# A change to a kernel

A Trainium2 kernel in Tile for eight cores. Each change is traced through the code before it is run; then its result is given, and at the end why.

## The inputs

From the reference program:

~~~python
kernel_name = 'mk_recurrent_d1_jaxref_r4_57a778'
~~~

The reference program's inputs, by name, type and shape, before any split over the cores:

~~~text
L0_attn_x: bfloat16 [16, 512, 256]
L0_attn_ln0_w: bfloat16 [256]
L0_attn_ln0_b: bfloat16 [256]
L0_attn_ln1_w: bfloat16 [256]
L0_attn_ln1_b: bfloat16 [256]
L0_attn_ln2_w: bfloat16 [256]
L0_attn_ln2_b: bfloat16 [256]
L0_attn_time_decay: bfloat16 [256]
L0_attn_time_first: bfloat16 [256]
L0_attn_tmk: bfloat16 [256]
L0_attn_tmv: bfloat16 [256]
L0_attn_tmr: bfloat16 [256]
L0_attn_Wk: bfloat16 [256, 256]
L0_attn_Wv: bfloat16 [256, 256]
L0_attn_Wr: bfloat16 [256, 256]
L0_attn_Wo: bfloat16 [256, 256]
L0_attn_cmk: bfloat16 [256]
L0_attn_cmr: bfloat16 [256]
L0_attn_Wfk: bfloat16 [1024, 256]
L0_attn_Wfr: bfloat16 [256, 256]
L0_attn_Wfv: bfloat16 [256, 1024]
L0_ffn_Wg: bfloat16 [256, 8]
L0_ffn_W1: bfloat16 [8, 256, 512]
L0_ffn_W2: bfloat16 [8, 512, 256]
~~~

## The kernel

This version passes the check below.

~~~python
import concourse.bass as bass
import concourse.tile as tile
from concourse import mybir
from concourse.masks import make_identity
from concourse.kernels.custom_comms.mesh import tile_mesh_allgather_device, tile_mesh_alltoall_device
F32 = mybir.dt.float32
BF = mybir.dt.bfloat16
I32 = mybir.dt.int32
A = mybir.AluOpType
ACT = mybir.ActivationFunctionType
AX = mybir.AxisListType
ET = mybir.EngineType
GROUPS = [list(range(8))]
EPS = 1e-5
CAP = 192
HC = CAP // 2
PENALTY = 5.0
BONUS = 8.0
VA = ["ln1_w", "ln1_b", "tmk", "tmv", "tmr", "time_decay", "time_first"]
VB = ["ln2_w", "ln2_b", "cmk", "cmr"]
class Op:
    __slots__ = ("eng", "deps", "users", "tab", "lat", "rank", "tens", "npend", "ready", "hot", "tail", "fin", "path")
class Ten:
    def __init__(self, make, cls=None):
        self.make, self.cls, self.t, self.left, self.live = make, cls, None, 0, False
    def __call__(self):
        if self.t is None:
            self.t = self.make()
        return self.t
    def __getitem__(self, k):
        return self()[k]
class Plan:
    HOP = {"P": 0.2, "A": 0.2, "D": 0.12, "G": 0.15, "S": 0.0}
    def __init__(self, slots):
        self.ops, self.wr, self.rd, self.slots = [], {}, {}, slots
        self.hot, self.bonus = False, 0.0
    def op(self, eng, cost=None, fn=None, r=(), w=(), lat=0.0, tab=None, tail=0.0, at=None):
        o = Op()
        o.eng = eng if isinstance(eng, dict) else {eng: (cost, fn)}
        o.tab, o.lat, o.tail, o.ready, o.users = tab, lat, tail, at or 0.0, []
        deps = {}
        for k in r:
            for q in self.wr.get(k, ()):
                deps[q] = None
        for k in w:
            for q in self.rd.get(k, ()):
                deps[q] = None
            if k in r:
                self.wr[k] = []
                self.rd[k] = []
        for k in r:
            if k not in w:
                self.rd.setdefault(k, []).append(o)
        for k in w:
            self.wr.setdefault(k, []).append(o)
        deps.pop(o, None)
        o.deps = list(deps)
        for q in o.deps:
            q.users.append(o)
        o.tens = []
        for k in list(r) + list(w):
            if isinstance(k, Ten) and k.cls and k not in o.tens:
                o.tens.append(k)
                k.left += 1
        o.hot, o.fin, o.rank = self.hot, None, self.bonus
        self.ops.append(o)
        return o
    def issue(self, penalty, tab0):
        ops = self.ops
        for o in reversed(ops):
            c = min(v[0] for v in o.eng.values())
            o.path = o.tail + c + o.lat + max((u.path for u in o.users), default=0.0) + 0.1
            o.rank += o.path
            o.npend = len(o.deps)
        free = {k: 0.0 for k in "PADGS"}
        cur, t = tab0, 0.0
        pend = [o for o in ops if o.npend == 0]
        slots = dict(self.slots)
        done, events, order = 0, [], []
        import heapq
        n = 0
        hots = [o for o in ops if o.hot]
        def est(h, depth):
            a = max(h.ready, t)
            for q in h.deps:
                if q.fin is None:
                    if depth > 2:
                        return 1e9
                    f = est(q, depth + 1) + min(v[0] for v in q.eng.values())
                else:
                    f = q.fin
                a = max(a, f + q.lat + 0.15)
            return a
        while done < len(ops):
            progress = True
            while progress:
                progress = False
                for e in "PADGS":
                    if free[e] > t + 1e-9:
                        continue
                    best, bs = None, -1e9
                    soon = min([est(h, 0) for h in hots if h.fin is None and e in h.eng] + [1e9])
                    for o in pend:
                        if e not in o.eng or o.ready > t + 1e-9:
                            continue
                        need = {}
                        for x in o.tens:
                            if not x.live:
                                need[x.cls] = need.get(x.cls, 0) + 1
                        if any(slots[c] < k for c, k in need.items()):
                            continue
                        c = o.eng[e][0]
                        if not o.hot and soon < t + c - 0.2:
                            continue
                        if len(o.eng) > 1:
                            other = [k for k in o.eng if k != e][0]
                            q = sum(p.eng[other][0] for p in pend if other in p.eng and p.rank > o.rank and p.ready <= t + 1e-9)
                            if max(free[other] - t, 0.0) + q + o.eng[other][0] < c:
                                continue
                        s = o.rank
                        if e == "A" and o.tab and o.tab != cur:
                            s -= penalty
                        if s > bs:
                            best, bs = o, s
                    if best is None:
                        continue
                    o = best
                    pend.remove(o)
                    c, fn = o.eng[e]
                    for x in o.tens:
                        if not x.live:
                            x.live = True
                            slots[x.cls] -= 1
                    if e == "A" and o.tab and o.tab != cur:
                        cur = o.tab
                        order.append(("tab", cur))
                        c += 1.3
                    free[e] = t + c
                    o.fin = t + c
                    heapq.heappush(events, (t + c, n, e, o))
                    n += 1
                    order.append((t, e, fn))
                    progress = True
            future = [o.ready for o in pend if o.ready > t + 1e-9]
            nt = min([events[0][0]] if events else [1e9])
            nt = min([nt] + future)
            assert nt < 1e8, "stuck"
            t = nt
            while events and events[0][0] <= t + 1e-9:
                _, _, e, o = heapq.heappop(events)
                done += 1
                for x in o.tens:
                    x.left -= 1
                    if x.left == 0:
                        slots[x.cls] += 1
                for u in o.users:
                    u.npend -= 1
                    hop = self.HOP[e] if (len(u.eng) > 1 or e not in u.eng) else 0.06
                    u.ready = max(u.ready, t + o.lat + hop)
                    if u.npend == 0:
                        pend.append(u)
        return order
def input_shard_spec():
    return {"L0_attn_x": (("core_a", "core_b", "hbm"), None, None)}
def kernel(tc: tile.TileContext, ins: dict, outs: list) -> None:
    nc = tc.nc
    T, S = nc.tensor, nc.scalar
    V, G = nc.vector, nc.gpsimd
    out = outs[0]
    x_d = ins["L0_attn_x"][:].flatten_outer_dims()
    zbuf = nc.dram_tensor("zslots", [8 * CAP, 256], BF)
    ybuf = nc.dram_tensor("yslots", [8 * CAP, 256], BF)
    with tc.tile_pool(name="cst", bufs=1) as cst, tc.tile_pool(name="big", bufs=1) as big, \
            tc.tile_pool(name="wk", bufs=2) as wk, tc.tile_pool(name="sm", bufs=1) as sm, \
            tc.tile_pool(name="ps", bufs=2, space=bass.MemoryType.PSUM) as ps, \
            tc.tile_pool(name="pm", bufs=3, space=bass.MemoryType.PSUM) as pm, tc.tile_pool(name="po_", bufs=2, space=bass.MemoryType.PSUM) as po_, \
            tc.tile_pool(name="pq", bufs=1, space=bass.MemoryType.PSUM) as pq:
        S.preload_act_table_set("natural_log_exp_and_others")
        x_sb = big.tile([128, 8, 256], BF, name="x_sb")
        xv = x_d.rearrange("(i p) c -> p i c", p=128)
        nc.sync.dma_start(out=x_sb[:, 0:4, :], in_=xv[:, 0:4, :])
        nc.sync.dma_start(out=x_sb[:, 4:8, :], in_=xv[:, 4:8, :])
        ident = cst.tile([128, 128], BF, name="ident")
        make_identity(nc, ident[:])
        wg = cst.tile([128, 2, 8], BF, name="wg")
        vrA = cst.tile([14, 128], BF, name="vrA")
        vrB = cst.tile([8, 128], BF, name="vrB")
        for i, n in enumerate(VA[:4]):
            nc.scalar.dma_start(out=vrA[2 * i:2 * i + 2, :], in_=ins["L0_attn_" + n][:].rearrange("(h p) -> h p", p=128))
        nc.sync.dma_start(out=wg[:], in_=ins["L0_ffn_Wg"][:].rearrange("(h p) e -> p h e", p=128))
        l0 = cst.tile([128, 512], BF, name="l0")
        for i, n in enumerate(VA[4:]):
            nc.sync.dma_start(out=vrA[8 + 2 * i:10 + 2 * i, :], in_=ins["L0_attn_" + n][:].rearrange("(h p) -> h p", p=128))
        nc.sync.dma_start(out=l0[:, 0:256], in_=ins["L0_attn_ln0_w"][:].rearrange("(o c) -> o c", o=1).broadcast_to([128, 256]))
        nc.sync.dma_start(out=l0[:, 256:512], in_=ins["L0_attn_ln0_b"][:].rearrange("(o c) -> o c", o=1).broadcast_to([128, 256]))
        nat = {}
        late = []
        for n in ["Wk", "Wv", "Wr", "Wo", "Wfr"]:
            nat[n] = cst.tile([128, 2, 256], BF, name="nat" + n)
            d_ = nc.sync.dma_start(out=nat[n][:], in_=ins["L0_attn_" + n][:].rearrange("(h p) c -> p h c", p=128))
            if n in ("Wo", "Wfr"):
                late.append(d_)
        natfk = big.tile([128, 8, 256], BF, name="zs")
        late.append(nc.sync.dma_start(out=natfk[:], in_=ins["L0_attn_Wfk"][:].rearrange("(h p) c -> p h c", p=128)))
        natfv = big.tile([128, 2, 1024], BF, name="ys")
        late.append(nc.sync.dma_start(out=natfv[:], in_=ins["L0_attn_Wfv"][:].rearrange("(h p) c -> p h c", p=128)))
        zero = cst.tile([128, 256], BF, name="zero")
        V.memset(zero[:], 0.0)
        late.append(nc.sync.dma_start(out=zbuf[:].rearrange("(p i) c -> p i c", p=128), in_=zero[:].unsqueeze(1).broadcast_to([128, 8 * CAP // 128, 256])))
        w1 = cst.tile([128, 16, 512], BF, name="w1")
        w2 = cst.tile([128, 32, 256], BF, name="w2")
        ones_bf = cst.tile([128, 128], BF, name="ones_bf")
        V.memset(ones_bf[:], 1.0)
        c40 = cst.tile([128, 1], F32, name="c40")
        V.memset(c40[:], 40.0)
        mhalf = cst.tile([128, 8], F32, name="mhalf")
        V.memset(mhalf[:], -0.5)
        exps = cst.tile([128, 8], F32, name="exps")
        for j in range(8):
            V.memset(exps[:, j:j + 1], 2.0 ** (-28 + 4 * j) if j < 7 else 4.0)
        steps = cst.tile([128, 10], F32, name="steps")
        for r_ in range(10):
            V.memset(steps[:, r_:r_ + 1], 8.0 ** -r_)
        idf = cst.tile([128, 128], F32, name="idf")
        make_identity(nc, idf[:])
        iot = cst.tile([128, 8], F32, name="iot")
        G.iota(iot[:], [[1, 8]], base=0, channel_multiplier=0, allow_small_or_imprecise_dtypes=True)
        gm = cst.tile([128, 8], F32, name="gm")
        G.memset(gm[:], 1.0)
        G.affine_select(gm[:], gm[:], [[-16, 8]], A.is_ge, 0.0, base=0, channel_multiplier=1)
        G.affine_select(gm[:], gm[:], [[16, 8]], A.is_ge, 0.0, base=15, channel_multiplier=-1)
        for i, n in enumerate(VB):
            G.dma_start(out=vrB[2 * i:2 * i + 2, :], in_=ins["L0_attn_" + n][:].rearrange("(h p) -> h p", p=128))
        srep = big.tile([128, 8, 8, 16], F32, name="kf1")
        G.tensor_copy(srep[:], idf[:].rearrange("p (j s) -> p s j", s=8).unsqueeze(2).broadcast_to([128, 8, 8, 16]))
        hT = big.tile([128, 2, 2, 514], BF, name="hTa")
        G.memset(hT[:, :, :, 0:2], 0.0)
        h2T = big.tile([128, 2, 2, 514], BF, name="hTb")
        G.memset(h2T[:, :, :, 0:2], 0.0)
        utri = cst.tile([128, 128], BF, name="utri")
        G.memset(utri[:], 1.0)
        G.affine_select(utri[:], utri[:], [[1, 128]], A.is_gt, 0.0, base=0, channel_multiplier=-1)
        hotp = cst.tile([128, 8, 18], BF, name="hotp")
        G.memset(hotp[:], 0.0)
        hot = hotp[:, :, 9:17]
        y = big.tile([128, 8, 256], BF, name="y")
        pps, aas, bbs = [], [], []
        for k in range(2):
            pps.append(cst.tile([128, 513], F32, name="pp%d" % k))
            aas.append(cst.tile([128, 514], BF, name="aa%d" % k))
            bbs.append(cst.tile([128, 514], BF, name="bb%d" % k))
            G.memset(pps[k][:, 0:1], -1e38)
            G.memset(aas[k][:, 0:1], 0.0)
            G.memset(bbs[k][:, 0:1], 0.0)
        B3 = [128, 8, 8]
        pl = Plan({"tp": 2, "mm": 3, "po": 2, "sr": 1, "t1": 1, "t2": 1, "hn": 2, "vsb": 2, "rc": 2, "H": 2, "mxx": 2, "mnn": 2, "ea": 2, "eb": 2, "er": 2, "Bv": 2, "den": 2, "num": 2, "gl": 2, "t": 2})
        op = pl.op
        def small(shape, name, dt=F32):
            return cst.tile(shape, dt, name=name)
        def ten(pool, shape, dt, name):
            return Ten(lambda: pool.tile(shape, dt, name=name), name)
        def arrive(key, at):
            op("S", 0.0, lambda: None, w=[key], at=at)
        for k_, at in (("x0", 3.2), ("x1", 4.5), ("wg", 5.0), ("vrA", 7.0), ("l0", 7.5), ("Wk", 8.3), ("Wv", 8.7), ("Wr", 9.1), ("vrB", 9.0),
                       ("const", 6.0), ("Wo", 16.0), ("Wfr", 16.5), ("Wfk", 18.0), ("Wfv", 20.0), ("w1", 30.0), ("w2", 36.0)):
            arrive(k_, at)
        mean, var, r, r0 = [small([128, 8], n) for n in ("mean", "var", "r", "r0")]
        pl.hot = True
        xT = big.tile([128, 2, 1024], BF, name="xT")
        def tposes(pt, src, n, off):
            for i in range(n):
                T.transpose(pt[:, off + i * 128:off + (i + 1) * 128], src(i), ident[:])
        for ch in range(2):
            pt = ten(ps, [128, 1024], BF, "tp")
            for hx in range(2):
                op("P", 0.43, lambda pt=pt, ch=ch, hx=hx: tposes(pt, lambda i: x_sb[:, 4 * hx + i, ch * 128:(ch + 1) * 128], 4, hx * 512), r=["x%d" % hx], w=[pt])
            op("A", 0.9, lambda pt=pt, ch=ch: S.copy(xT[:, ch, :], pt[:]), r=[pt], w=["xT"])
        def stats(src, lo_, n, mean_, var_, key, res, tag):
            st = small([128, n, 6], "st" + tag)
            for i in range(n):
                op("D", 0.335, lambda i=i: V.bn_stats(st[:, i, :], src[:, lo_ + i, :]), r=[key(i)], w=[(tag, "st")])
            me, mo = st[:, :, 1], st[:, :, 4]
            t = small([128, n], "stt" + tag)
            def f1():
                V.tensor_tensor(t[:], me, mo, A.subtract)
                V.tensor_tensor(var_, st[:, :, 2], st[:, :, 5], A.add)
                V.tensor_tensor(mean_, me, mo, A.add)
                V.tensor_tensor(t[:], t[:], t[:], A.mult)
                V.tensor_scalar(var_, var_, 1.0 / 256.0, EPS, A.mult, A.add)
                V.tensor_scalar(mean_, mean_, 0.5, None, A.mult)
                V.scalar_tensor_tensor(var_, t[:], 0.25, var_, A.mult, A.add)
            op("D", 0.6, f1, r=[(tag, "st")], w=res)
        stats(x_sb, 0, 8, mean[:], var[:], lambda i: "x%d" % (i // 4), ["mean", "var"], "x")
        def rsq_ops(dst, v, kin, kout, tag):
            op("A", 0.1, lambda: S.activation(dst, v, ACT.Ln), r=[kin], w=[(tag, "ln")], tab="exp")
            op("A", 0.1, lambda: S.activation(dst, dst, ACT.Exp, scale=-0.5), r=[(tag, "ln")], w=[kout], tab="exp")
        rsq_ops(r[:], var[:], "var", "r", "rx")
        plg = ten(po_, [128, 9, 8], F32, "po")
        def f():
            for ch in range(2):
                T.matmul(plg[:, 8, :], ones_bf[:], wg[:, ch, :], start=ch == 0, stop=ch == 1)
        op("P", 0.1, f, r=["wg"], w=[plg])
        def f():
            for i in range(8):
                for ch in range(2):
                    T.matmul(plg[:, i, :], xT[:, ch, i * 128:(i + 1) * 128], wg[:, ch, :], start=ch == 0, stop=ch == 1)
        op("P", 0.5, f, r=["wg", "xT"], w=[plg])
        cs, v2, mx, se, nmr = [small([128, 8], n) for n in ("cs", "v2", "mx", "se", "nmr")]
        lg = small(B3, "lg")
        pe = small([128, 8, 8], "pe")
        op("D", 0.08, lambda: V.tensor_copy(cs[:], plg[:, 8, :]), r=[plg], w=["cs"])
        op("D", 0.14, lambda: V.tensor_tensor(lg[:], mean[:].unsqueeze(2).broadcast_to(B3), cs[:].unsqueeze(1).broadcast_to(B3), A.mult), r=["mean", "cs"], w=["lg"])
        op("D", 0.14, lambda: V.tensor_tensor(lg[:], plg[:, 0:8, :], lg[:], A.subtract), r=[plg, "lg"], w=["lg"])
        op("D", 0.14, lambda: V.tensor_tensor(lg[:], lg[:], r[:].unsqueeze(2).broadcast_to(B3), A.mult), r=["lg", "r"], w=["lg"])
        op("D", 0.14, lambda: V.reduce_max(mx[:], lg[:], AX.X), r=["lg"], w=["mx"])
        op("D", 0.14, lambda: V.tensor_tensor(lg[:], lg[:], mx[:].unsqueeze(2).broadcast_to(B3), A.subtract), r=["lg", "mx"], w=["lg"])
        op("A", 0.15, lambda: S.activation(lg[:], lg[:], ACT.Exp), r=["lg"], w=["lg"], tab="exp")
        op("D", 0.14, lambda: V.reduce_sum(se[:], lg[:], AX.X), r=["lg"], w=["se"])
        op("D", 0.12, lambda: V.reciprocal(se[:], se[:]), r=["se"], w=["se"])
        op("D", 0.14, lambda: V.tensor_tensor(pe[:].rearrange("p e i -> p i e"), lg[:], se[:].unsqueeze(2).broadcast_to(B3), A.mult), r=["lg", "se"], w=["pe"])
        vals = small([128, 8, 8], "vals")
        op("G", 0.1, lambda: tile_mesh_alltoall_device(tc, vals[:], pe[:], replica_groups=GROUPS), r=["pe"], w=["vals"], lat=1.3)
        pl.hot = False
        def f():
            V.tensor_scalar(v2[:], var[:], -EPS, None, A.add)
            V.tensor_tensor(v2[:], v2[:], r[:], A.mult)
            V.tensor_tensor(v2[:], v2[:], r[:], A.mult)
            V.tensor_scalar(v2[:], v2[:], EPS, None, A.add)
        op("D", 0.5, f, r=["var", "r"], w=["v2"])
        rsq_ops(r0[:], v2[:], "v2", "r0a", "r0x")
        op("D", 0.08, lambda: V.tensor_tensor(r0[:], r0[:], r[:], A.mult), r=["r0a", "r"], w=["r0"])
        op("D", 0.08, lambda: V.scalar_tensor_tensor(nmr[:], mean[:], -1.0, r[:], A.mult, A.mult), r=["mean", "r"], w=["nmr"])
        vc, om = small([128, 22], "vc"), small([128, 22], "om")
        for key, vr_, lo_, n in (("vA", vrA, 0, 14), ("vB", vrB, 14, 8)):
            pv = ten(po_, [128, n], BF, "po")
            op("P", 0.1, lambda pv=pv, vr_=vr_, n=n: T.transpose(pv[:], vr_[:], ident[0:n, 0:n]), r=["vr" + key[1]], w=[pv])
            op("D", 0.1, lambda pv=pv, lo_=lo_, n=n: V.tensor_copy(vc[:, lo_:lo_ + n], pv[:]), r=[pv], w=[key])
            op("D", 0.1, lambda lo_=lo_, n=n: V.tensor_scalar(om[:, lo_:lo_ + n], vc[:, lo_:lo_ + n], -1.0, 1.0, A.mult, A.add), r=[key], w=["o" + key])
        col = {n: [vc[:, 2 * i + h:2 * i + h + 1] for h in range(2)] for i, n in enumerate(VA + VB)}
        ocol = {n: [om[:, 2 * i + h:2 * i + h + 1] for h in range(2)] for i, n in enumerate(VA + VB)}
        dec = small([128, 4], "dec")
        op("A", 0.1, lambda: S.activation(dec[:, 0:2], vc[:, 10:12], ACT.Exp), r=["vA"], w=["dec0"], tab="exp")
        op("D", 0.08, lambda: V.tensor_scalar(dec[:, 2:4], dec[:, 0:2], -1.0, None, A.mult), r=["dec0"], w=["dec"])
        wcol = [dec[:, 2 + h:3 + h] for h in range(2)]
        ucol = col["time_first"]
        ebase, iod, t8, t8b = [small([128, 8], n) for n in ("ebase", "iod", "t8", "t8b")]
        gidx, thr0 = small([128, 1], "gidx"), small([128, 1], "thr0")
        def f():
            V.tensor_scalar(t8[:], iot[:], 1.0, None, A.add)
            V.tensor_tensor(t8b[:], exps[:], gm[:], A.mult)
            V.tensor_tensor(t8[:], t8[:], gm[:], A.mult)
            V.reduce_sum(thr0[:], t8b[:], AX.X)
            V.reduce_sum(gidx[:], t8[:], AX.X)
            V.tensor_scalar(ebase[:], iot[:], float(CAP), None, A.mult)
            V.tensor_scalar(iod[:], iot[:], -1.0, 8.0, A.mult, A.add)
        op("D", 0.7, f, r=["const"], w=["const2"])
        z = big.tile([128, 8, 256], BF, name="z")
        x0 = big.tile([128, 8, 256], BF, name="x0")
        def ln_T(src, b, wn, bn, dst, keyin, keyout, tag, pool_rsq):
            m, v, rr = [small([128, 4], n + tag) for n in ("m1", "v1", "r1")]
            stats(src, 4 * b, 4, m[:], v[:], lambda i: (keyin, b, i // 2), [(tag, "m"), (tag, "v")], tag)
            if pool_rsq:
                op("G", 1.0, lambda: G.tensor_tensor(rr[:], v[:], mhalf[:, 0:4], A.pow), r=[(tag, "v")], w=[(tag, "r")])
            else:
                rsq_ops(rr[:], v[:], (tag, "v"), (tag, "r"), tag + "q")
            h = ten(wk, [128, 4, 256], BF, "hn")
            for i in range(4):
                op("D", 0.256, lambda i=i: V.tensor_scalar(h[:, i, :], src[:, 4 * b + i, :], m[:, i:i + 1], rr[:, i:i + 1], A.subtract, A.mult), r=[(tag, "m"), (tag, "r"), (keyin, b, i // 2)], w=[h])
            pt = ten(ps, [128, 2, 512], BF, "tp")
            for ch in range(2):
                def f(ch=ch):
                    for i in range(4):
                        T.transpose(pt[:, ch, i * 128:(i + 1) * 128], h[:, i, ch * 128:(ch + 1) * 128], ident[:])
                op("P", 0.35, f, r=[h], w=[pt])
                op("A", 0.66, lambda ch=ch: S.activation(dst[:, ch, b, 2:514], pt[:, ch, :], ACT.Identity, bias=col[bn][ch], scale=col[wn][ch]), r=[pt, "vB" if wn == "ln2_w" else "vA"], w=[(keyout, b, ch), (keyout, b)])
        for b in range(2):
            zz = ten(wk, [128, 4, 256], BF, "hn")
            for i in range(4):
                ti = 4 * b + i
                op("D", 0.256, lambda zz=zz, i=i, ti=ti: V.tensor_scalar(zz[:, i, :], x_sb[:, ti, :], mean[:, ti:ti + 1], r0[:, ti:ti + 1], A.subtract, A.mult), r=["mean", "r0"], w=[zz])
            for hx in range(2):
                op("D", 0.335, lambda zz=zz, hx=hx: V.tensor_tensor(zz[:, 2 * hx:2 * hx + 2], zz[:, 2 * hx:2 * hx + 2], l0[:, 0:256].unsqueeze(1).broadcast_to([128, 2, 256]), A.mult), r=[zz, "l0"], w=[("zz", b, hx), zz])
                def addb(E, zz=zz, hx=hx, b=b):
                    E.tensor_tensor(x0[:, 4 * b + 2 * hx:4 * b + 2 * hx + 2, :], zz[:, 2 * hx:2 * hx + 2], l0[:, 256:512].unsqueeze(1).broadcast_to([128, 2, 256]), A.add)
                op({"D": (0.335, lambda f=addb: f(V)), "G": (1.1, lambda f=addb: f(G))}, r=[("zz", b, hx), "l0", zz], w=[("x0", b, hx)])
            ln_T(x0, b, "ln1_w", "ln1_b", hT, "x0", "hT", "a%d" % b, False)
        for i in range(8):
            op("A", 0.45, lambda i=i: S.activation(z[:, i, :], x_sb[:, i, :], ACT.Identity, bias=nmr[:, i:i + 1], scale=r[:, i:i + 1]), r=["nmr", "r"], w=["z"])
        def wTp(n):
            pt = ten(ps, [128, 2, 256], BF, "tp")
            def f():
                for ch in range(2):
                    for oh in range(2):
                        T.transpose(pt[:, ch, oh * 128:(oh + 1) * 128], nat[n][:, oh, ch * 128:(ch + 1) * 128], ident[:])
            op("P", 0.4, f, r=[n], w=[pt])
            return pt
        def wT(n, mixer, vk):
            pt = wTp(n)
            res = cst.tile([128, 2, 2, 256], BF, name="T" + n)
            for ch in range(2):
                for k, c_ in ((0, col), (1, ocol)):
                    op({"A": (0.36, lambda k=k, ch=ch, c_=c_: S.mul(res[:, k, ch, :], pt[:, ch, :], c_[mixer][ch])),
                        "D": (0.4, lambda k=k, ch=ch, c_=c_: V.tensor_scalar(res[:, k, ch, :], pt[:, ch, :], c_[mixer][ch], None, A.mult))}, r=[pt, vk, "o" + vk], w=["T" + n])
            return res
        def anycopy(dst, src, ca, cd, r, w, tail=0.0):
            op({"A": (ca, lambda: S.copy(dst(), src())), "D": (cd, lambda: V.tensor_copy(dst(), src()))}, r=r, w=w, tail=tail)
        WkT, WvT, WrT = wT("Wk", "tmk", "vA"), wT("Wv", "tmv", "vA"), wT("Wr", "tmr", "vA")
        WoT = cst.tile([128, 2, 256], BF, name="TWo")
        pto = wTp("Wo")
        anycopy(lambda: WoT[:], lambda: pto[:], 0.48, 0.6, [pto], ["TWo"])
        WfrT = wT("Wfr", "cmr", "vB")
        WfkT = cst.tile([128, 2, 1024], BF, name="TWfk")
        WfvT = cst.tile([128, 8, 256], BF, name="TWfv")
        for ch in range(2):
            pt = ten(ps, [128, 1024], BF, "tp")
            def f(pt=pt, ch=ch):
                for hb in range(8):
                    T.transpose(pt[:, hb * 128:(hb + 1) * 128], natfk[:, hb, ch * 128:(ch + 1) * 128], ident[:])
            op("P", 0.7, f, r=["Wfk"], w=[pt])
            op("A", 0.9, lambda pt=pt, ch=ch: S.copy(WfkT[:, ch, :], pt[:]), r=[pt], w=["TWfk"])
        for k in range(2):
            pt = ten(ps, [128, 4, 256], BF, "tp")
            def f(pt=pt, k=k):
                for hb in range(4):
                    for ch in range(2):
                        T.transpose(pt[:, hb, ch * 128:(ch + 1) * 128], natfv[:, ch, (4 * k + hb) * 128:(4 * k + hb + 1) * 128], ident[:])
            op("P", 0.7, f, r=["Wfv"], w=[pt])
            op("A", 0.9, lambda pt=pt, k=k: S.mul(WfvT[:, 4 * k:4 * k + 4, :], pt[:], 0.5), r=[pt], w=["TWfv"])
        pl.hot = True
        pr_ = ten(pq, [128, 8, 64], F32, "sr")
        def f():
            for s_ in range(8):
                rep_ = T.matmul(pr_[:, s_, :], srep[:, s_].rearrange("p g j -> p (g j)"), vals[:].rearrange("p r i -> p (r i)"), start=True, stop=True)
            for d_ in late:
                tc.add_manual_dep(d_.ins, rep_.ins.name, mybir.DependencyInfo(mybir.DependencyClass.Sync, mybir.DependencyReason.DATA), reason="the exchange goes ahead of these loads")
        for w_, src in ((w1, ins["L0_ffn_W1"][:].rearrange("e (h p) f -> p (e h) f", p=128)), (w2, ins["L0_ffn_W2"][:].rearrange("e (h p) d -> p (e h) d", p=128))):
            k_ = w_.shape[1] // 2
            for q in range(2):
                late.append(nc.sync.dma_start(out=w_[:, q * k_:(q + 1) * k_, :], in_=src[:, q * k_:(q + 1) * k_, :]))
        op("P", 1.3, f, r=["vals", "const"], w=[pr_])
        vr = small([128, 512], "vr")
        anycopy(lambda: vr[:], lambda: pr_[:].rearrange("p s f -> p (s f)"), 0.48, 0.6, [pr_], ["vr"])
        junk = sm.tile([128, 512], BF, name="junk")
        thr, lo, scl, nb = [small([128, 1], n) for n in ("thr", "lo", "scl", "nb")]
        t7 = small([128, 7], "t7")
        stp, gst = small([128, 10], "stp"), small([128, 10], "gst")
        def count(thr_, key, rnd):
            c, n, g = small([128, 1], "cnt%d" % (rnd % 2)), small([128, 1], "ngt%d" % (rnd % 2)), small([128, 7], "ge%d" % (rnd % 2))
            op("D", 0.663, lambda: V.tensor_scalar(junk[:], vr[:], thr_, 0.0, A.is_ge, A.add, accum_out=c[:]), r=["vr", key], w=[("c", rnd)])
            pc = ten(pq, [128, 8], F32, "sr")
            op("P", 0.35, lambda: T.matmul(pc[:], c[:].broadcast_to([128, 128]), gm[:], start=True, stop=True), r=[("c", rnd)], w=[pc])
            op("D", 0.08, lambda: V.tensor_scalar(g[:], pc[:, 0:7], 1024.0, 0.0, A.is_ge, A.add, accum_out=n[:]), r=[pc], w=[("n", rnd)])
            return g, n
        g0, n0 = count(thr0[:], "const2", 99)
        op("D", 0.08, lambda: V.tensor_tensor(t7[:], g0[:], exps[:, 0:7], A.mult), r=[("n", 99)], w=["t7"])
        op("D", 0.08, lambda: V.reduce_max(lo[:], t7[:], AX.X), r=["t7"], w=[("lo", 0)])
        op("D", 0.07, lambda: V.tensor_scalar(scl[:], lo[:], 2.0 ** -28, 2.0, A.max, A.mult), r=[("lo", 0)], w=["scl"])
        op("D", 0.13, lambda: V.tensor_scalar(stp[:], steps[:], scl[:], None, A.mult), r=["scl"], w=["stp"])
        op("D", 0.13, lambda: V.tensor_scalar(gst[:], stp[:], gidx[:], None, A.mult), r=["stp", "const2"], w=["gst"])
        op("D", 0.07, lambda: V.tensor_tensor(thr[:], lo[:], gst[:, 0:1], A.add), r=[("lo", 0), "gst"], w=[("thr", 0)])
        for rnd in range(9):
            g_, n_ = count(thr[:], ("thr", rnd), rnd)
            if rnd < 8:
                op("D", 0.07, lambda rnd=rnd: V.tensor_tensor(nb[:], lo[:], gst[:, rnd + 1:rnd + 2], A.add), r=[("lo", rnd), "gst", ("thr", rnd)], w=[("nb", rnd)])
                op("D", 0.13, lambda rnd=rnd, n_=n_: V.scalar_tensor_tensor(thr[:], n_[:], stp[:, rnd:rnd + 1], nb[:], A.mult, A.add), r=[("n", rnd), ("nb", rnd)], w=[("thr", rnd + 1)])
            op("D", 0.13, lambda rnd=rnd, n_=n_: V.scalar_tensor_tensor(lo[:], n_[:], stp[:, rnd:rnd + 1], lo[:], A.mult, A.add), r=[("n", rnd), ("lo", rnd)] + ([("nb", rnd)] if rnd < 8 else []), w=[("lo", rnd + 1)])
        thrs = small([128, 8, 1], "thrs")
        op("G", 0.1, lambda: tile_mesh_allgather_device(tc, thrs[:], lo[:], "R p f -> S p R f", replica_groups=GROUPS), r=[("lo", 9)], w=["thrs"], lat=1.6)
        sel, key, q3, ov = [small(B3, n) for n in ("sel", "key", "q3", "ov")]
        kmx, gw, smx, hg, slf = [small([128, 8], n) for n in ("kmx", "gw", "smx", "hg", "slf")]
        def chain(fns, first, lastk):
            prev = first
            for i, (c, fn) in enumerate(fns):
                nxt = [lastk] if i == len(fns) - 1 else [(lastk, i)]
                op("D", c, fn, r=prev, w=nxt)
                prev = nxt
        chain([
            (0.14, lambda: V.tensor_tensor(sel[:], pe[:], thrs[:].rearrange("p e f -> p (e f)").unsqueeze(2).broadcast_to(B3), A.is_ge)),
            (0.14, lambda: V.tensor_tensor(key[:], pe[:], sel[:], A.mult)),
            (0.14, lambda: V.scalar_tensor_tensor(key[:], sel[:], -1.0, key[:], A.add, A.add)),
            (0.14, lambda: V.reduce_max(kmx[:], key[:].rearrange("p e i -> p i e"), AX.X)),
            (0.08, lambda: V.tensor_scalar(kmx[:], kmx[:], 0.0, -2.0, A.is_ge, A.mult)),
            (0.14, lambda: V.tensor_tensor(q3[:], pe[:], kmx[:].unsqueeze(1).broadcast_to(B3), A.add)),
            (0.14, lambda: V.tensor_tensor(key[:], key[:], q3[:], A.max)),
            (0.14, lambda: V.reduce_max(gw[:], key[:].rearrange("p e i -> p i e"), AX.X)),
            (0.14, lambda: V.tensor_tensor(sel[:], key[:], gw[:].unsqueeze(1).broadcast_to(B3), A.is_equal)),
            (0.14, lambda: V.tensor_tensor(sel[:], sel[:], iod[:].unsqueeze(2).broadcast_to(B3), A.mult)),
            (0.14, lambda: V.reduce_max(smx[:], sel[:].rearrange("p e i -> p i e"), AX.X)),
            (0.14, lambda: V.tensor_tensor(hot, sel[:], smx[:].unsqueeze(1).broadcast_to(B3), A.is_equal)),
        ], ["thrs", "pe", "const2"], "hot")
        op("D", 0.08, lambda: V.tensor_scalar(hg[:], gw[:], 0.5, None, A.mult), r=["hot"], w=["hg"])
        prk_ = ten(pq, [128, 8, 9], F32, "sr")
        def f():
            T.matmul(prk_[:], utri[:], hotp[:, :, 9:18], start=True, stop=False)
            for d in range(1, 9):
                T.matmul(prk_[:], ones_bf[:], hotp[:, :, 9 - d:18 - d], start=False, stop=d == 8)
        op("P", 0.9, f, r=["hot"], w=[prk_])
        rk = small([128, 8, 9], "rk")
        slot, mxi, mxf = small([128, 8], "slot", I32), small([128, 1], "mxi", I32), small([128, 1], "mxf")
        op("D", 0.14, lambda: V.tensor_copy(rk[:], prk_[:]), r=[prk_], w=["rk"])
        chain([
            (0.11, lambda: V.tensor_scalar(ov[:], rk[:, :, 0:8], float(CAP), 8192.0, A.is_ge, A.mult)),
            (0.14, lambda: V.tensor_tensor(ov[:], ov[:], rk[:, :, 0:8], A.add)),
            (0.14, lambda: V.tensor_tensor(ov[:], ov[:], ebase[:].unsqueeze(2).broadcast_to(B3), A.add)),
            (0.14, lambda: V.tensor_tensor(ov[:], ov[:], hot, A.mult)),
            (0.14, lambda: V.reduce_sum(slf[:], ov[:].rearrange("p e i -> p i e"), AX.X)),
            (0.08, lambda: V.tensor_copy(slot[:], slf[:])),
        ], ["rk"], "slot")
        op("D", 0.08, lambda: V.reduce_max(mxf[:], rk[:, :, 8], AX.X), r=["rk"], w=["mxf"])
        op("D", 0.08, lambda: V.tensor_copy(mxi[:], mxf[:]), r=["mxf"], w=["mxi"])
        pl.hot = False
        last = G.to_reg(8 * CAP - 1)
        spc = small([128, 8], "spc")
        for i in range(8):
            def f(i=i):
                G.memset(spc[:, i:i + 1], 0.0)
                d_ = G.indirect_dma_start(zbuf[:], bass.IndirectOffsetOnAxis(slot[:, i:i + 1], 0), z[:, i, :], None, bounds_check=last, oob_is_err=False)
                if i:
                    tc.declare_no_dep(d_.ins, group="scatter", reason="slots are distinct")
                tc.add_to_no_dep_group("scatter", d_.ins)
            op("G", 0.99, f, r=["slot", "z"], w=["zbuf"], lat=2.0)
        rw = big.tile([128, 2, 1024], BF, name="rw")
        x1 = x0
        xk2 = big.tile([128, 2, 2, 512], BF, name="xk2")
        kfs = [big.tile([128, 8, 512], BF, name="kf%d" % b) for b in range(2)]
        def proj(W, nW, b, oh, after=()):
            pk = ten(pm, [128, 512], F32, "mm")
            def f():
                n = 0
                for which in range(2):
                    for ch in range(2):
                        T.matmul(pk[:], W[:, which, ch, oh * 128:(oh + 1) * 128], hT[:, ch, b, 2 - which:514 - which], start=n == 0, stop=n == 3)
                        n += 1
            op("P", 1.2, f, r=[nW, ("hT", b)] + list(after), w=[pk])
            return pk
        def tt(out_, a, b_, alu, r, w, both=True):
            d = {"D": (0.335, lambda: V.tensor_tensor(out_(), a(), b_(), alu))}
            if both:
                d["G"] = (1.11, lambda: G.tensor_tensor(out_(), a(), b_(), alu))
            op(d, r=r, w=w)
        def wkv(g):
            b, oh = g // 2, g % 2
            pk = proj(WkT, "TWk", b, oh, [("ppd", g - 1)] if g else [])
            pp, aa, bb = pps[g % 2], aas[g % 2], bbs[g % 2]
            kp, ka, kb = ("pp", g % 2), ("aa", g % 2), ("bb", g % 2)
            op("D", 1.12, lambda: V.tensor_tensor_scan(pp[:, 1:513], wcol[oh].broadcast_to([128, 512]), pk[:], -1e38, A.add, A.max), r=["dec", pk], w=[kp, ("ppd", g)])
            H = ten(wk, [128, 512], BF, "H")
            op("D", 0.6, lambda: V.tensor_tensor(H[:], pk[:], pp[:, 0:512], A.subtract), r=[kp, pk, ("ppd", g)], w=[H])
            mxx, mnn = ten(wk, [128, 2, 512], BF, "mxx"), ten(wk, [128, 2, 512], BF, "mnn")
            for dst, alu in ((mnn, A.min), (mxx, A.max)):
                op("D", 0.263, lambda dst=dst, alu=alu: V.tensor_scalar(dst[:, 0, :], H[:], wcol[oh], 0.0, A.subtract, alu), r=[H, "dec"], w=[dst])
                op("D", 0.263, lambda dst=dst, alu=alu: V.tensor_scalar(dst[:, 1, :], H[:], ucol[oh], 0.0, A.add, alu), r=[H, "vA"], w=[dst])
            ea, eb = ten(wk, [128, 2, 512], BF, "ea"), ten(wk, [128, 2, 512], BF, "eb")
            op("A", 0.95, lambda: S.activation(eb[:], mnn[:], ACT.Exp), r=[mnn], w=[eb], tab="exp")
            op("A", 0.95, lambda: S.activation(ea[:], mxx[:], ACT.Exp, scale=-1.0), r=[mxx], w=[ea], tab="exp")
            pv, pr = proj(WvT, "TWv", b, oh, [("ppd", g)]), proj(WrT, "TWr", b, oh, [("ppd", g)])
            vsb = ten(wk, [128, 512], BF, "vsb")
            op("A", 0.48, lambda: S.copy(vsb[:], pv[:]), r=[pv], w=[vsb])
            rc = ten(wk, [128, 512], F32, "rc")
            er = ten(wk, [128, 512], BF, "er")
            op("A", 0.57, lambda: S.activation(rc[:], pr[:], ACT.Relu, bias=c40[:]), r=[pr], w=[rc])
            op("A", 0.61, lambda: S.activation(er[:], rc[:], ACT.Exp, scale=-1.0, bias=c40[:]), r=[rc], w=[er], tab="exp")
            op("G", 0.58, lambda: G.tensor_scalar(er[:], er[:], 1.0, 1.0, A.add, A.mult), r=[er], w=[er])
            Bv = ten(wk, [128, 2, 512], BF, "Bv")
            tt(lambda: Bv[:, 0, :], lambda: eb[:, 0, :], lambda: vsb[:], A.mult, [eb, vsb], [("bv", g, 0), Bv])
            tt(lambda: Bv[:, 1, :], lambda: eb[:, 1, :], lambda: vsb[:], A.mult, [eb, vsb], [("bv", g, 1), Bv])
            op("D", 1.12, lambda: V.tensor_tensor_scan(bb[:, 1:513], ea[:, 0, :], eb[:, 0, :], 0.0, A.mult, A.add), r=[ea, eb], w=[kb, ("bbd", g)])
            den, num = ten(wk, [128, 512], BF, "den"), ten(wk, [128, 512], BF, "num")
            tt(lambda: den[:], lambda: bb[:, 0:512], lambda: ea[:, 1, :], A.mult, [kb, ("bbd", g), ea], [den])
            tt(lambda: den[:], lambda: den[:], lambda: eb[:, 1, :], A.add, [den, eb], [den])
            tt(lambda: den[:], lambda: den[:], lambda: er[:], A.mult, [den, er], [den])
            ld = ten(wk, [128, 512], F32, "rc")
            op("A", 0.52, lambda: S.activation(ld[:], den[:], ACT.Ln), r=[den], w=[ld], tab="exp")
            op("A", 0.52, lambda: S.activation(den[:], ld[:], ACT.Exp, scale=-1.0), r=[ld, den], w=[den], tab="exp")
            op("D", 1.12, lambda: V.tensor_tensor_scan(aa[:, 1:513], ea[:, 0, :], Bv[:, 0, :], 0.0, A.mult, A.add), r=[ea, ("bv", g, 0), Bv], w=[ka, ("aad", g)])
            tt(lambda: num[:], lambda: aa[:, 0:512], lambda: ea[:, 1, :], A.mult, [ka, ("aad", g), ea], [num])
            tt(lambda: num[:], lambda: num[:], lambda: Bv[:, 1, :], A.add, [num, Bv, ("bv", g, 1)], [num])
            tt(lambda: rw[:, oh, b * 512:(b + 1) * 512], lambda: num[:], lambda: den[:], A.mult, [num, den], [("rw", b)])
        def post(b):
            for i2 in range(2):
                po = ten(po_, [128, 2, 256], F32, "po")
                ti = 4 * b + 2 * i2
                def f(po=po, ti=ti):
                    for i in range(2):
                        for ch in range(2):
                            T.matmul(po[:, i, :], rw[:, ch, (ti + i) * 128:(ti + i + 1) * 128], WoT[:, ch, :], start=ch == 0, stop=ch == 1)
                op("P", 0.65, f, r=[("rw", b), "TWo"], w=[po])
                op("D", 0.6, lambda po=po, ti=ti: V.tensor_tensor(x1[:, ti:ti + 2, :], x0[:, ti:ti + 2, :], po[:], A.add), r=[po, ("x0", b, i2)], w=[("x1", b, i2)])
            ln_T(x1, b, "ln2_w", "ln2_b", h2T, "x1", "h2T", "b%d" % b, b == 1)
            for ch in range(2):
                t1, t2 = ten(sm, [128, 512], BF, "t1"), ten(sm, [128, 512], BF, "t2")
                op("D", 0.263, lambda t1=t1, ch=ch: V.tensor_scalar(t1[:], h2T[:, ch, b, 2:514], col["cmk"][ch], None, A.mult), r=[("h2T", b, ch)], w=[t1])
                op("D", 0.263, lambda t2=t2, ch=ch: V.tensor_scalar(t2[:], h2T[:, ch, b, 1:513], ocol["cmk"][ch], None, A.mult), r=[("h2T", b, ch), "ovB"], w=[t2])
                tt(lambda ch=ch: xk2[:, ch, b, :], lambda t1=t1: t1[:], lambda t2=t2: t2[:], A.add, [t1, t2], [("xk2", b)])
        s_sb = big.tile([128, 8, 256], BF, name="s_sb")
        TAIL = 14.0
        def cmix(b):
            kf = kfs[b]
            for hb in range(8):
                pk = ten(pm, [128, 512], F32, "mm")
                def f(pk=pk, hb=hb):
                    for ch in range(2):
                        T.matmul(pk[:], WfkT[:, ch, hb * 128:(hb + 1) * 128], xk2[:, ch, b, :], start=ch == 0, stop=ch == 1)
                op("P", 0.55, f, r=[("xk2", b), "TWfk"], w=[pk])
                op("A", 0.48, lambda pk=pk, hb=hb: S.activation(kf[:, hb, :], pk[:], ACT.Relu), r=[pk], w=[("kfr", b, hb)])
                tt(lambda hb=hb: kf[:, hb, :], lambda hb=hb: kf[:, hb, :], lambda hb=hb: kf[:, hb, :], A.mult, [("kfr", b, hb)], [("kf", b)])
            for i2 in range(2):
                ti = 4 * b + 2 * i2
                prk = ten(pm, [128, 2, 256], F32, "mm")
                def f(prk=prk, i2=i2):
                    for i in range(2):
                        n = 0
                        for which in range(2):
                            for ch in range(2):
                                o_ = 2 - which + (2 * i2 + i) * 128
                                T.matmul(prk[:, i, :], h2T[:, ch, b, o_:o_ + 128], WfrT[:, which, ch, :], start=n == 0, stop=n == 3)
                                n += 1
                op("P", 1.2, f, r=[("h2T", b), "TWfr"], w=[prk])
                thf = Ten(lambda b=b, i2=i2: cst.tile([128, 2, 256], BF, name="thf%d" % (2 * b + i2)))
                op("A", 0.48, lambda thf=thf, prk=prk: S.activation(thf[:], prk[:], ACT.Tanh, scale=0.5), r=[prk], w=[thf], tab="gelu")
                pkv = ten(po_, [128, 2, 256], F32, "po")
                def f(pkv=pkv, i2=i2):
                    for i in range(2):
                        for hb in range(8):
                            T.matmul(pkv[:, i, :], kf[:, hb, (2 * i2 + i) * 128:(2 * i2 + i + 1) * 128], WfvT[:, hb, :], start=hb == 0, stop=hb == 7)
                op("P", 2.5, f, r=[("kf", b), "TWfv"], w=[pkv])
                t = ten(wk, [128, 2, 256], BF, "t")
                op("D", 0.66, lambda t=t, thf=thf, pkv=pkv: V.scalar_tensor_tensor(t[:], thf[:], 1.0, pkv[:], A.add, A.mult), r=[thf, pkv], w=[t])
                tt(lambda t=t: t[:], lambda t=t: t[:], lambda ti=ti: x1[:, ti:ti + 2, :], A.add, [t, ("x1", b, i2)], [t])
                for i in range(2):
                    op("D", 0.2, lambda t=t, i=i, ti=ti: V.tensor_scalar(s_sb[:, ti + i, :], t[:, i, :], hg[:, ti + i:ti + i + 1], None, A.mult), r=[t, "hg"], w=["s"], tail=TAIL)
        zs = big.tile([HC, 16, 256], BF, name="zs")
        zsT = big.tile([128, 2, 8 * CAP], BF, name="zsT")
        ys = big.tile([HC, 16, 256], BF, name="ys")
        def moe_all():
            for k in range(4):
                op("S", 0.8, lambda k=k: nc.sync.dma_start(out=zs[:, 4 * k:4 * k + 4, :], in_=zbuf[2 * CAP * k:2 * CAP * (k + 1), :].rearrange("(i p) c -> p i c", p=HC)), r=["zbuf"], w=[("zs", k)], lat=2.0)
                pt = ten(ps, [128, 2, 2 * CAP], BF, "tp")
                def f(pt=pt, k=k):
                    for ch in range(2):
                        for i in range(4):
                            T.transpose(pt[:, ch, i * HC:(i + 1) * HC], zs[:, 4 * k + i, ch * 128:(ch + 1) * 128], ident[0:HC, 0:HC])
                op("P", 0.7, f, r=[("zs", k)], w=[pt])
                anycopy(lambda k=k: zsT[:, :, k * 2 * CAP:(k + 1) * 2 * CAP], lambda pt=pt: pt[:], 0.7, 0.85, [pt], [("zsT", k)])
                for e in (2 * k, 2 * k + 1):
                    gl = ten(wk, [128, 4, CAP], BF, "gl")
                    for fp in range(2):
                        ph = ten(pm, [128, 2, CAP], F32, "mm")
                        def f(ph=ph, e=e, fp=fp):
                            for f_ in range(2):
                                for ch in range(2):
                                    ff = 2 * fp + f_
                                    T.matmul(ph[:, f_, :], w1[:, 2 * e + ch, ff * 128:(ff + 1) * 128], zsT[:, ch, e * CAP:(e + 1) * CAP], start=ch == 0, stop=ch == 1)
                        op("P", 0.5, f, r=[("zsT", k), "w1"], w=[ph])
                        op("A", 0.38, lambda ph=ph, gl=gl, fp=fp: S.activation(gl[:, 2 * fp:2 * fp + 2, :], ph[:], ACT.Gelu), r=[ph], w=[gl], tab="gelu")
                    po = ten(po_, [HC, 2, 256], F32, "po")
                    def f(po=po, gl=gl, e=e):
                        for st_ in range(2):
                            for f_ in range(4):
                                T.matmul(po[:, st_, :], gl[:, f_, st_ * HC:(st_ + 1) * HC], w2[:, 4 * e + f_, :], start=f_ == 0, stop=f_ == 3)
                    op("P", 1.2, f, r=[gl, "w2"], w=[po])
                    anycopy(lambda e=e: ys[:, 2 * e:2 * e + 2, :], lambda po=po: po[:], 0.48, 0.6, [po], [("ys", k)])
                op("S", 0.8, lambda k=k: nc.sync.dma_start(out=ybuf[2 * CAP * k:2 * CAP * (k + 1), :].rearrange("(i p) c -> p i c", p=HC), in_=ys[:, 4 * k:4 * k + 4, :]), r=[("ys", k)], w=["ybuf"], lat=2.0)
        op("G", 1.74, lambda: G.memset(y[:], 0.0), w=["y0"])
        for g in range(4):
            pl.bonus = BONUS if g < 2 else 0.0
            wkv(g)
            if g % 2:
                post(g // 2)
        moe_all()
        for i in range(8):
            op("G", 0.96, lambda i=i: G.indirect_dma_start(y[:, i, :], None, ybuf[:], bass.IndirectOffsetOnAxis(slot[:, i:i + 1], 0), bounds_check=last, oob_is_err=False), r=["ybuf", "slot", "y0"], w=["y"], lat=2.0, tail=TAIL)
        for b in range(2):
            pl.bonus = BONUS if b == 0 else 0.0
            cmix(b)
        order = pl.issue(PENALTY, "exp")
        with tc.manual_schedule(engines={ET.PE, ET.Activation, ET.DVE, ET.Pool}):
            for it in order:
                if it[0] == "tab":
                    S.preload_act_table_set("natural_log_exp_and_others" if it[1] == "exp" else "gelu_and_others")
                else:
                    it[2]()
            cnt_r = nc.values_load(mxi[0:1, 0:1], engines=[ET.PE, ET.Activation, ET.DVE], min_val=0, max_val=1024)
            with tc.If(cnt_r > CAP):
                zT = big.tile([128, 2, 1024], BF, name="xT")
                for ch in range(2):
                    pt = ps.tile([128, 1024], BF, name="tp")
                    for i in range(8):
                        T.transpose(pt[:, i * 128:(i + 1) * 128], z[:, i, ch * 128:(ch + 1) * 128], ident[:])
                    S.copy(zT[:, ch, :], pt[:])
                hf32 = sm.tile(B3, F32, name="hf32")
                V.tensor_copy(hf32[:], hot)
                V.memset(y[:], 0.0)
                for e in range(8):
                    for hf in range(2):
                        glf = big.tile([128, 4, 512], BF, name="rw")
                        for ff in range(4):
                            ph = pm.tile([128, 512], F32, name="mm")
                            for ch in range(2):
                                T.matmul(ph[:], w1[:, 2 * e + ch, ff * 128:(ff + 1) * 128], zT[:, ch, hf * 512:(hf + 1) * 512], start=ch == 0, stop=ch == 1)
                            S.activation(glf[:, ff, :], ph[:], ACT.Gelu)
                        for i in range(4):
                            po = pm.tile([128, 256], F32, name="mm")
                            for f in range(4):
                                T.matmul(po[:], glf[:, f, i * 128:(i + 1) * 128], w2[:, 4 * e + f, :], start=f == 0, stop=f == 3)
                            ti = hf * 4 + i
                            V.scalar_tensor_tensor(y[:, ti, :], po[:], hf32[:, e, ti:ti + 1], y[:, ti, :], A.mult, A.add)
            of = out[:].flatten_outer_dims().rearrange("(r i p) c -> p r i c", r=8, p=128)
            for q in range(4):
                ti = 2 * q
                tg = wk.tile([128, 2, 256], BF, name="den")
                for i in range(2):
                    S.activation(tg[:, i, :], y[:, ti + i, :], ACT.Tanh, scale=hg[:, ti + i:ti + i + 1])
                V.scalar_tensor_tensor(tg[:], tg[:], 1.0, y[:, ti:ti + 2, :], A.add, A.mult)
                V.tensor_tensor(tg[:], tg[:], s_sb[:, ti:ti + 2, :], A.mult)
                mine = wk.tile([128, 2, 256], BF, name="mine")
                V.tensor_tensor(mine[:], tg[:], x_sb[:, ti:ti + 2, :], A.add)
                every = big.tile([128, 8, 512], BF, name=["zs", "zsT", "kf0", "ys"][q])
                tile_mesh_allgather_device(tc, every[:], mine[:].rearrange("p i c -> p (i c)"), "R p f -> S p R f", replica_groups=GROUPS)
                for i in range(2):
                    nc.sync.dma_start(out=of[:, :, ti + i, :], in_=every[:, :, i * 256:(i + 1) * 256])
~~~

## The check

Each version is built for the chip and then run in the instruction-level simulator with its race detector on. The run must end, and the outputs must be finite and agree with the reference within bounds. A version can fail by a data race, a semaphore race, a deadlock, NaN or inf, wrong values, a read of memory that it has not written, or a refusal by the build. The simulator fills memory that was never written with NaN and refuses most reads of bytes that still belong to an earlier tile. Tile gives a tile its slot at its first write; tiles of one tag take their slots in the order in which the code first writes them, while other ready work may be reordered; a deadlock over slots is found when the kernel is built.

## Change 1, to the kernel above

~~~diff
--- before.py
+++ after.py
@@ -1,6 +1,7 @@
 import concourse.bass as bass
 import concourse.tile as tile
 from concourse import mybir
+from concourse.libnrt import PhysicalAddress, get_dma_mask_from_physical, logical_to_physical_core_id
 from concourse.masks import make_identity
 from concourse.kernels.custom_comms.mesh import tile_mesh_allgather_device, tile_mesh_alltoall_device
 F32 = mybir.dt.float32
@@ -706,16 +707,24 @@
                             ti = hf * 4 + i
                             V.scalar_tensor_tensor(y[:, ti, :], po[:], hf32[:, e, ti:ti + 1], y[:, ti, :], A.mult, A.add)
             of = out[:].flatten_outer_dims().rearrange("(r i p) c -> p r i c", r=8, p=128)
-            for q in range(4):
-                ti = 2 * q
-                tg = wk.tile([128, 2, 256], BF, name="den")
-                for i in range(2):
-                    S.activation(tg[:, i, :], y[:, ti + i, :], ACT.Tanh, scale=hg[:, ti + i:ti + i + 1])
-                V.scalar_tensor_tensor(tg[:], tg[:], 1.0, y[:, ti:ti + 2, :], A.add, A.mult)
-                V.tensor_tensor(tg[:], tg[:], s_sb[:, ti:ti + 2, :], A.mult)
-                mine = wk.tile([128, 2, 256], BF, name="mine")
-                V.tensor_tensor(mine[:], tg[:], x_sb[:, ti:ti + 2, :], A.add)
-                every = big.tile([128, 8, 512], BF, name=["zs", "zsT", "kf0", "ys"][q])
-                tile_mesh_allgather_device(tc, every[:], mine[:].rearrange("p i c -> p (i c)"), "R p f -> S p R f", replica_groups=GROUPS)
-                for i in range(2):
-                    nc.sync.dma_start(out=of[:, :, ti + i, :], in_=every[:, :, i * 256:(i + 1) * 256])
+            every = [cst.tile([128, 2, 8, 512], BF, name=n) for n in ("w1", "w2")]
+            with tc.collective(replica_groups=GROUPS, shared_outs=[e_[:] for e_ in every], sems=4) as cc:
+                for q in range(4):
+                    ti = 2 * q
+                    ev = every[q // 2][:, q % 2]
+                    tg = wk.tile([128, 2, 256], BF, name="den")
+                    for i in range(2):
+                        S.activation(tg[:, i, :], y[:, ti + i, :], ACT.Tanh, scale=hg[:, ti + i:ti + i + 1])
+                    V.scalar_tensor_tensor(tg[:], tg[:], 1.0, y[:, ti:ti + 2, :], A.add, A.mult)
+                    V.tensor_tensor(tg[:], tg[:], s_sb[:, ti:ti + 2, :], A.mult)
+                    V.tensor_tensor(x_sb[:, ti:ti + 2, :], tg[:], x_sb[:, ti:ti + 2, :], A.add)
+                    for arm in tc.SwitchCoreId([ET.Pool]):
+                        rank = arm.logical % 8
+                        ph = [logical_to_physical_core_id(arm.logical - rank + k, arm.node_id_4, trn_type="TRN2") for k in range(8)]
+                        masks = [get_dma_mask_from_physical(p_, ph[0]) for p_ in ph]
+                        d = PhysicalAddress.from_phys(ph[0])
+                        cc.remote_dma(ev[:, rank, :], x_sb[:, ti:ti + 2, :].rearrange("p i c -> p (i c)"), remote_sem=cc.sems[q], pid=d.pnc, routing_id=d.rid, dma_engine_mask=masks[rank])
+                        if rank == 0:
+                            cc.wait_inc(cc.sems[q], sum(bin(m_).count("1") for m_ in masks), acquire=[ev])
+                    for i in range(2):
+                        nc.sync.dma_start(out=of[:, :, ti + i, :], in_=ev[:, :, i * 256:(i + 1) * 256])
~~~

### Trace

1. The hunks in order.
 - Import hunk: adds `PhysicalAddress, get_dma_mask_from_physical, logical_to_physical_core_id`. No buffer is touched.
 - Tail, buffers: `every` in pool `big` under tags `zs`, `zsT`, `kf0`, `ys` becomes two tiles `[128, 2, 8, 512]` BF in `cst` under tags `w1` and `w2`. The tile `mine` (pool `wk`) is gone and the sum goes into `x_sb[:, ti:ti + 2, :]`.
 - Tail, exchange: four calls of `tile_mesh_allgather_device` become one `tc.collective` with `sems=4`. A Pool switch over core ids holds one `cc.remote_dma` per arm, and a `cc.wait_inc` only under `if rank == 0`.
 - Tail, output: the two `nc.sync.dma_start` per q remain, reading `ev[:, :, i * 256:(i + 1) * 256]`.

2. Space. `w1` is `[128, 16, 512]` BF: 16*512*2 = 16384 bytes per partition. `w2` is `[128, 32, 256]` BF: 32*256*2 = 16384. The new tiles take 2*8*512*2 = 16384 each, so neither slot grows. Tag `mine` (1 KiB by 2 bufs) leaves. Space closes.

3. Are the weights dead when the new tiles take the slots? The last readers of `w1` and `w2` are the matmuls in `moe_all` and those under `tc.If(cnt_r > CAP)`. Both stand before `every = [cst.tile(...)...]` in the code. A release depends on all accessors of the old tile, the conditional ones included, so the local order holds. Remote writers need the destination to be ready as well; `shared_outs=[e_[:] for e_ in every]` names both destinations to the collective. Its handshake is not printed, so only the intent can be read.

4. The in-place sum. `V.tensor_tensor(x_sb[:, ti:ti + 2, :], tg[:], x_sb[:, ti:ti + 2, :], A.add)` has output and second input at identical addresses, BF, 2*256 elements. A two-source op has no 2-port mode, so the split of one tensor into halves does not arise, and the output does not run ahead of its own reads. Does a later reader need the old `x_sb`? The readers are the transposes, `bn_stats`, the `zz` ops and the `z` activations, all issued earlier. The fallback uses `z`. Trip q=0 writes tiles 0 and 1, q=1 writes 2 and 3, q=3 writes 6 and 7, so no trip overwrites what an earlier send still reads. This closes.

5. Indices of the send. For q=0, `ev = every[0][:, 0]`, shape `[128, 8, 512]`. For q=1 it is `every[0][:, 1]`, and for q=3 `every[1][:, 1]`. Destination `ev[:, rank, :]` is `[128, 512]`; the source `x_sb[:, ti:ti + 2, :]` rearranged is also `[128, 512]`. Partitions sit in dim 0 on both sides. The eight senders use disjoint 512-element rows, so they do not overlap.

6. Who receives? `d = PhysicalAddress.from_phys(ph[0])` with `pid=d.pnc, routing_id=d.rid`. For arm 0, rank=0 and `ph[0]` is core 0. For arm 3, rank=3 and k=0 gives logical 3-3+0 = 0, again core 0. For arm 7, 7-7+0 = 0. So all eight sends for each q land in core 0's `ev`. There is one `remote_dma` per arm and no loop over destinations; `ph` in full is used only to make `masks`.

7. Semaphore count. Arm r sends with `dma_engine_mask=masks[r]`. The wait on rank 0 is for `sum(bin(m_).count("1") for m_ in masks)`, the engines of all eight sends together. Each participating engine posting one increment matches that sum. Each q has its own `cc.sems[q]`, so a send for q=1 cannot fill the wait for q=0, and the full count is the point at which all data has landed. On core 0 no increment is missing, and cores 1 to 7 wait for nothing. No hang follows from these lines.

8. Does the output DMA on core 0 wait for the arrival? `acquire=[ev]` hands the tile over at the wait, and the DMA out reads `ev` later in the code, so core 0 has a write-then-read dependency. Core 0's output, `of[:, :, ti + i, :]` from `ev[:, r, i*256...]`, has the same layout as before: row r of `ev` goes to index r of `of`. This closes for core 0.

9. What do cores 1 to 7 read? The lines `for i in range(2): nc.sync.dma_start(out=of[:, :, ti + i, :], in_=ev[:, :, i * 256:(i + 1) * 256])` lie outside the switch and outside `if rank == 0`, so they run on every core. On core 3, who has written `ev`? By step 6 no send names core 3 as destination, its own included. No memset or local copy into `every` exists. The acquire in arm 0 is not executed on core 3. For q=0 and q=1 the bytes under `ev` there are the MoE weights of the old `w1`, loaded by the two sync DMAs of the exchange step.

10. The old code for comparison: `tile_mesh_allgather_device(tc, every[:], ...)` filled `every` on each core, and each core then wrote the full output. The removed block therefore took with it both the data and the arrival wait on seven cores. The trace-time acquire lets the dependency tracker count `ev` as written, so a refusal at build is not implied; the fault shows at run time.

11. How does it show? For q=0, i=0 on core 3, the DMA reads 8 rows of 256 elements on 128 partitions of a tile that core 3 never received. Those bytes still hold the earlier `w1`, and the simulator refuses such reads. If that ownership were already passed on by `shared_outs`, the output of core 3 would be fill or weights, NaN or wrong. Only a check that looks at core 0 alone, with no objection to the reads elsewhere, would let it through; the printed lines do not settle which cores' outputs are compared.

12. Remaining legality. The remote DMA source and destination are both SBUF, so PSUM does not come in. No crossbar transpose is issued on any queue, so the hang of transposes beside remote writes has no first half. The local send of core 0 to itself uses `masks[0]`; whether that mask is valid is not printed.

13. Weighing. Core 0's path holds together: sums, rows, counts and the acquire agree. On cores 1 to 7 the output DMAs read `ev` with no writer on any schedule, met at the first q. The forecast is a read of memory that still holds another tile's data. Wrong values or NaN in those cores' outputs come next, and a pass remains possible only if the other cores' reads and outputs are not examined.

Verdict before the run: it reads memory that it has not written, or goes out of bounds (chance of passing: 30 in 100).

### Result

The version read memory that it had not written, or went out of bounds.

~~~text
concourse.bass_interp.WorkerFailure: Worker process crashed during simulation: 2 (exit code 1), 3 (exit code 1), 4 (exit code 1), 5 (exit code 1), 6 (exit code 1), 7 (exit code 1), 8 (exit code 1)
Worker 2 raised RuntimeError: Attempt to read data for sbuf tensor w1_2201 (id: 253) accessed memory that's potentially conflicting with
- w1_158 (line 211, id: 20)
(The other workers' errors are in this exception's `raised`, and on stderr.)
~~~

## Trying a fix

Steps 6 and 9 found it: workers 2 to 8 are the seven cores no send names. Their output DMAs read w1_2201 over bytes still owned by w1_158, the weights. Each core must receive all eight rows and acquire them.

~~~diff
--- before.py
+++ after.py
@@ -722,9 +722,9 @@
                         rank = arm.logical % 8
                         ph = [logical_to_physical_core_id(arm.logical - rank + k, arm.node_id_4, trn_type="TRN2") for k in range(8)]
-                        masks = [get_dma_mask_from_physical(p_, ph[0]) for p_ in ph]
-                        d = PhysicalAddress.from_phys(ph[0])
-                        cc.remote_dma(ev[:, rank, :], x_sb[:, ti:ti + 2, :].rearrange("p i c -> p (i c)"), remote_sem=cc.sems[q], pid=d.pnc, routing_id=d.rid, dma_engine_mask=masks[rank])
-                        if rank == 0:
-                            cc.wait_inc(cc.sems[q], sum(bin(m_).count("1") for m_ in masks), acquire=[ev])
+                        masks = [get_dma_mask_from_physical(p_, ph[rank]) for p_ in ph]
+                        for k in range(8):
+                            d = PhysicalAddress.from_phys(ph[k])
+                            cc.remote_dma(ev[:, rank, :], x_sb[:, ti:ti + 2, :].rearrange("p i c -> p (i c)"), remote_sem=cc.sems[q], pid=d.pnc, routing_id=d.rid, dma_engine_mask=get_dma_mask_from_physical(ph[rank], ph[k]))
+                        cc.wait_inc(cc.sems[q], sum(bin(m_).count("1") for m_ in masks), acquire=[ev])
                     for i in range(2):
                         nc.sync.dma_start(out=of[:, :, ti + i, :], in_=ev[:, :, i * 256:(i + 1) * 256])
~~~

Each arm now sends its row to all eight cores, itself included, and announces the engines of the eight sends that arrive there, so every row of ev has a writer before the output DMAs. The space is unchanged. The risks are the engine masks of the other pairs, arms whose totals differ at the join, and a ready handshake that must cover every destination. These weigh less than the closed fault. Chance of passing: 77 in 100.

The patched version passed the check.

The pass confirms the cause and cures the fault (the patched version was not run on a chip). Each core's `ev` now has eight writers. It gives up the gather to core 0 alone: "must receive all eight rows" holds only while each core runs the output DMAs, and confining those to core 0 is another place to mend. The read of `w1_2201` is printed for worker 2 alone; for the others it was a guess.

## Why change 1 failed

By the check's rule, the simulator refuses most reads of a tile, these output DMAs' among them, where its bytes still belong to an earlier one. Before the change, `tile_mesh_allgather_device` filled `every` on each core; under the change, seven of them read it unfilled.

On a chip (not run) those cores would store weight bytes as output. Core 0's data is unaffected by these reads. Whether anything consumes the other cores' `out`, or shares it, is not printed.

The trace in hindsight. The forecast was right. Steps 6 and 9 decided it.

Step 7 is false in "cores 1 to 7 wait for nothing", and step 10 in saying that the arrival wait went on seven cores: the DMAs follow the join, so they wait for the largest announced count, and the join pads the other arms up to it. Nothing in that wait brings data. The finding of no hang stands.

Step 11's doubt is settled: ownership had not passed on through `shared_outs`, so the read itself was refused. The possible pass of step 13 is excluded, since reads on the other cores are examined. Which cores' outputs are compared stays open, as the patched version fills all of them. For the handshake and the masks that steps 3 and 12 left open, the patched version shows only that the check accepts them with eight destinations.

To carry over. When an all-gather becomes a gather to one core, list every later reader of the destination and check that it too is confined to that core, or that something else writes what it reads on the other cores; a count announced in one arm does not put data on the others.
